# A change to a kernel

A Trainium2 kernel in Tile. Each change is traced through the code before it is run; then its result is given, and at the end why.

## The kernel

This version passes the check below. Lines that stand in the diff are not repeated here, as marked.

~~~python
from collections import deque
from contextlib import ExitStack
import concourse.bass as bass
import concourse.tile as tile
from concourse import bass_isa, mybir
from concourse._compat import with_exitstack
from concourse.masks import make_identity
F32 = mybir.dt.float32
I32 = mybir.dt.int32
U8 = mybir.dt.uint8
AF = mybir.ActivationFunctionType
ALU = mybir.AluOpType
AX = mybir.AxisListType
PSUM = bass.MemoryType.PSUM
DRAM = bass.MemoryType.DRAM
# ... lines 16 to 21 stand in the diff
LN_EPS = 1e-5
COS_EPS = 1e-4
TINY = 1e-37
MAGIC = 1597463007.0
@with_exitstack
def gnn_stack(ctx: ExitStack, tc: tile.TileContext, a: dict, N: int, out: bass.AP):
    nc = tc.nc
    NT = (N + P - 1) // P
    NP = NT * P
    NB = (NP + CH - 1) // CH
    LASTP = N - (NT - 1) * P
    assert LASTP == P - 1
    def bw(b):
        return min(CH, NP - b * CH)
    def tiles_of(b):
        return range(4 * b, min(4 * b + 4, NT))
    const = ctx.enter_context(tc.tile_pool(name="const", bufs=1))
    big = ctx.enter_context(tc.tile_pool(name="big", bufs=1))
    wts = ctx.enter_context(tc.tile_pool(name="wts", bufs=1))
    cols = ctx.enter_context(tc.tile_pool(name="cols", bufs=2))
    mpool = ctx.enter_context(tc.tile_pool(name="mpool", bufs=2))
    work = ctx.enter_context(tc.tile_pool(name="work", bufs=2))
    dram = ctx.enter_context(tc.tile_pool(name="dram", bufs=1, space=DRAM))
    ps_o = ctx.enter_context(tc.tile_pool(name="ps_o", bufs=5, space=PSUM))
    ps_b = ctx.enter_context(tc.tile_pool(name="ps_b", bufs=3, space=PSUM))
    def bank(name):
        return ps_b.tile([P, CH], F32, tag="pb", name=name)
    ident = const.tile([P, P], F32, name="ident")
    make_identity(nc, ident)
    ones = const.tile([P, P], F32, name="ones")
    nc.vector.memset(ones, 1.0)
    ispad = ident[:, P - 1 : P]
    notpad = const.tile([P, 1], F32, name="notpad")
    nc.vector.tensor_scalar(
        notpad, ispad, -1.0, 1.0, ALU.mult, ALU.add
    )
    V = [
        [big.tile([P, D + 1], F32, name=f"v{i}_{t}") for t in range(NT)]
        for i in range(2)
# ... lines 61 to 67 stand in the diff
        return t
    def load_w(name, pool=wts, tag=None):
        src = a[name].rearrange("(h p) n -> p h n", p=P)
        return load("w_" + name, [P, 2, a[name].shape[1]], src, pool, tag)
    w = {}
    def rsqrt(dst, v, n):
        g = cols.tile([P, n], I32, tag="rs_g", name="rs_g")
        nc.vector.tensor_scalar(g, v.bitcast(I32), -0.5, MAGIC, ALU.mult, ALU.add)
        y = g.bitcast(F32)
        vh = cols.tile([P, n], F32, tag="rs_v", name="rs_v")
        nc.vector.tensor_scalar(vh, v, -0.5, None, ALU.mult)
        for k in range(3):
            q = cols.tile([P, n], F32, tag="rs_q", name="rs_q")
            nc.vector.tensor_tensor(q, y, y, ALU.mult)
            nc.vector.tensor_tensor(q, q, vh, ALU.mult)
            z = dst if k == 2 else cols.tile([P, n], F32, tag="rs_y", name="rs_y")
# ... lines 84 to 90 stand in the diff
                nc.tensor.matmul(
                    pr[:, s * D : (s + 1) * D],
                    ac[:, h, s : s + 1].to_broadcast([P, P]),
                    wt[:, h, :],
                    start=(h == 0),
                    stop=(h == 1),
                )
# ... lines 98 to 106 stand in the diff
        wk = load_w("l2_wk", wts, "scratch2")
        bq = load("bq", [P, 2], a["l2_bq"])
        w["v"] = load_w("l2_wvt")
# ... lines 110 to 115 stand in the diff
                nc.tensor.matmul(
                    pg[:, f * D : (f + 1) * D],
                    wq[:, h, f * P : (f + 1) * P],
                    wk[:, h, :],
                    start=(h == 0),
                    stop=(h == 1),
# ... lines 122 to 127 stand in the diff
                nc.tensor.matmul(
                    pu[:, f : f + 1],
                    wk[:, h, f * P : (f + 1) * P],
                    bq[:, h : h + 1],
                    start=(h == 0),
                    stop=(h == 1),
                )
        u = wts.tile([P, 2], F32, tag="u", name="u")
        nc.scalar.copy(u, pu[:, :2])
        w["G"], w["u"] = G, u
# ... lines 138 to 143 stand in the diff
                nc.tensor.matmul(
                    pw[:, f * D : (f + 1) * D],
                    w0t[:, h, f * P : (f + 1) * P],
                    w1[:, h, :],
                    start=(h == 0),
                    stop=(h == 1),
# ... lines 150 to 155 stand in the diff
                nc.tensor.matmul(
                    pw[:, f * D : (f + 1) * D],
                    w1[:, h, f * P : (f + 1) * P],
                    w0t[:, h, :],
                    start=(h == 0),
                    stop=(h == 1),
# ... lines 162 to 173 stand in the diff
        xT = work.tile([P, 2, CH], F32, tag="x4k", name="xT", bufs=2)
        nc.sync.dma_start(
            xT[:, :, :wd],
            a["xT"].rearrange("(h p) n -> p h n", p=P)[:, :, g * CH : g * CH + wd],
        )
        xTs[g] = xT
    def load_x(g):
        for t in tiles_of(g):
            nc.sync.dma_start(V[0][t][:, :D], a["x"][t * P : (t + 1) * P, :])
    def prep0(g):
        wd = bw(g)
        xT = xTs[g]
        ts_ = tiles_of(g)
        ss = cols.tile([P, 2, 4], F32, tag="ss", name="ss")
        if len(ts_) < 4:
            nc.vector.memset(ss, 1.0)
        qks = []
        for k, t in enumerate(ts_):
            pm = bank("pqk")
            for h in range(2):
                nc.tensor.matmul(
                    pm[:, : 2 * H],
                    xT[:, h, k * P : (k + 1) * P],
                    w["qk"][:, h, :],
                    start=(h == 0),
# ... lines 199 to 232 stand in the diff
    masks = {}
    def new_mask(b):
        return mpool.tile([P, NT * CH], U8, tag="mask", name="mask")
    def mask(b, j, n=1):
        wd = bw(b)
        return masks[b][:, j * wd : (j + n) * wd]
    def fetch_mask(b):
        m = new_mask(b)
        nc.sync.dma_start(m[:, : NT * bw(b)], mask_d[b])
# ... lines 242 to 248 stand in the diff
        nc.sync.dma_start(st[:, : 2 * wd], src[:, j * wd : (j + 2) * wd])
        stages[b, j] = st
    def take_adj(b, j):
        wd = bw(b)
        st = stages.pop((b, j))[:, : 2 * wd]
        nc.vector.tensor_scalar(mask(b, j, 2), st, 0, None, ALU.is_gt)
        if j == 0:
            adj_sum[b] = work.tile([P, 2 * CH], I32, tag="acc", name="acc", bufs=1)
            nc.scalar.copy(adj_sum[b][:, : 2 * wd], st)
        else:
            acc = adj_sum[b][:, : 2 * wd]
            nc.vector.tensor_tensor(acc, acc, st, ALU.add)
    anyadj = {}
# ... lines 262 to 268 stand in the diff
        n = len(tiles_of(b))
        pa = bank("pasum")
        for k in range(n):
            nc.tensor.matmul(
                pa[:, k : k + 1],
                af[:, k * P : (k + 1) * P],
                ones[:, :1],
                start=True,
                stop=True,
            )
        am = cols.tile([P, 4], F32, tag="am0", name="am0")
        nc.vector.tensor_scalar(am[:, :n], pa[:, :n], 0.0, 0.5, ALU.is_gt, ALU.mult)
# ... lines 281 to 287 stand in the diff
        return e
    def weights0(b, j):
# ... lines 290 to 297 stand in the diff
            FT[j // 4][:, 0, (j % 4) * P : (j % 4 + 1) * P],
            FT[b][:, 1, :wd],
            start=True,
            stop=True,
        )
        t_ = work.tile([P, CH], F32, tag="a", name="ex", bufs=3)
        nc.scalar.activation(t_[:, :wd], ps[:, :wd], AF.Exp)
        return masked(b, j, t_)
    gq = {}
    def block2(b):
        wd = bw(b)
        g = work.tile([P, 2, CH], F32, tag="x4k", name="gT", bufs=2)
        for o in range(2):
            pm = bank("pgq")
            for h in range(2):
                nc.tensor.matmul(
                    pm[:, :wd],
                    w["G"][:, h, o * P : (o + 1) * P],
                    FT[b][:, h, :wd],
                    start=(h == 0),
                    stop=(h == 1),
                )
            nc.scalar.activation(
                g[:, o, :wd], pm[:, :wd], AF.Identity, bias=w["u"][:, o : o + 1]
            )
            yield
        gm = cols.tile([P, 2], F32, tag="gm", name="gm")
        nc.vector.tensor_reduce(
            gm, g[:, :, :wd], AX.X, ALU.max, apply_absolute_value=True
        )
        nc.vector.tensor_tensor(gm, gm, gm, ALU.mult)
        g1 = cols.tile([P, 1], F32, tag="g1", name="g1")
        nc.vector.tensor_tensor(g1, gm[:, 0:1], gm[:, 1:2], ALU.add)
        yield
        pn = bank("pn")
        nc.tensor.matmul(pn[:, :1], ones, g1, start=True, stop=True)
        yield
        n2 = cols.tile([P, 1], F32, tag="n2", name="n2")
        nc.vector.tensor_scalar(n2, pn[:, :1], TINY, None, ALU.max)
        off = cols.tile([P, 1], F32, tag="off", name="off")
        rsqrt(off, n2, 1)
        nc.vector.tensor_tensor(off, off, n2, ALU.mult)
        nc.vector.tensor_scalar(off, off, -1.0, 80.0, ALU.mult, ALU.add)
        nc.vector.tensor_scalar(off, off, 0.0, None, ALU.min)
        gq[b] = g, off
    def weights2(b, j):
        wd = bw(b)
        g, off = gq[b]
        ps = bank("ps")
        for h in range(2):
            nc.tensor.matmul(
                ps[:, :wd],
                FT[j // 4][:, h, (j % 4) * P : (j % 4 + 1) * P],
                g[:, h, :wd],
                start=(h == 0),
                stop=(h == 1),
            )
        t_ = work.tile([P, CH], F32, tag="a", name="ex", bufs=3)
        nc.scalar.activation(
            t_[:, :wd], ps[:, :wd], AF.Exp, bias=off, scale=1.0 / D**0.5
        )
        return masked(b, j, t_)
    class Gat:
        def __init__(self, key):
            self.row = w["row_" + key]
            self.sd = cols.tile([P, 2, NT], F32, tag="sd", name="sd")
            self.th = cols.tile([P, NT], F32, tag="th", name="th")
            self.rh = cols.tile([P, NT], F32, tag="rh", name="rh")
            self.nrh = cols.tile([P, NT], F32, tag="nrh", name="nrh")
            self.u = {}
        def scores(self, t, x):
            for i in range(2):
                jk = work.tile([P, D], F32, tag="ejunk", name="ejunk", bufs=2)
                nc.vector.tensor_tensor_reduce(
                    jk,
                    x,
                    self.row[:, i, :],
                    1.0,
                    0.0,
                    ALU.mult,
                    ALU.add,
                    self.sd[:, i, t : t + 1],
                )
        def shift(self, n):
            mx = cols.tile([P, 2], F32, tag="mx", name="mx")
            nc.vector.tensor_reduce(mx, self.sd[:, :, :n], AX.X, ALU.max)
            am = cols.tile([P, 2], F32, tag="am", name="am")
            nc.gpsimd.partition_all_reduce(am, mx, P, bass_isa.ReduceOp.max)
            self.nd = cols.tile([P, 1], F32, tag="nd", name="nd")
            self.nc = cols.tile([P, 1], F32, tag="ncs", name="ncs")
            self.ub = cols.tile([P, 1], F32, tag="ub", name="ub")
            nc.vector.tensor_scalar(self.nd, am[:, 1:2], -BETA, None, ALU.mult)
            nc.vector.tensor_tensor(self.nc, am[:, 0:1], am[:, 1:2], ALU.add)
            nc.vector.tensor_scalar(
                self.nc, self.nc, -BETA, 60.0, ALU.mult, ALU.add
            )
            nc.vector.tensor_scalar(self.nc, self.nc, 0.0, None, ALU.min)
            nc.vector.tensor_tensor(self.ub, self.nc, self.nd, ALU.subtract)
        def keys(self, lo, hi):
            d = self.sd[:, 1, lo:hi]
            nc.scalar.activation(self.th[:, lo:hi], d, AF.Exp, bias=self.nd)
            nc.scalar.activation(
                self.rh[:, lo:hi], d, AF.Exp, bias=self.nc, scale=ALPHA
            )
            nc.vector.tensor_scalar(
                self.nrh[:, lo:hi], self.rh[:, lo:hi], -1.0, None, ALU.mult
            )
        def block(self, b):
            wd = bw(b)
            pb = bank("pbc")
            for k, t in enumerate(tiles_of(b)):
                nc.tensor.transpose(
                    pb[:, k * P : (k + 1) * P],
                    self.sd[:, 0, t : t + 1].to_broadcast([P, P]),
                    ident,
                )
            u = work.tile([P, CH], F32, tag="u", name="u", bufs=2)
            nc.scalar.activation(
                u[:, :wd], pb[:, :wd], AF.Exp, bias=self.ub, scale=BETA
            )
            self.u[b] = u
        def weights(self, b, j):
            wd = bw(b)
            t_ = work.tile([P, CH], F32, tag="a", name="re", bufs=3)
            nc.scalar.activation(
                t_[:, :wd],
                self.u[b][:, :wd],
                AF.Relu,
# ... lines 426 to 432 stand in the diff
                self.rh[:, j : j + 1],
                mask(b, j),
                ALU.add,
                ALU.mult,
            )
            return e
    class Sum:
        def __init__(self):
            self.acc = cols.tile([P, D], F32, tag="xsum", name="xsum")
# ... lines 442 to 483 stand in the diff
                nc.vector.tensor_scalar(
                    z_[:, k : k + 1], pos[k][:, D : D + 1], TINY, None, ALU.max
                )
# ... lines 487 to 511 stand in the diff
                    pl[:, k * P : (k + 1) * P],
# ... lines 513 to 604 stand in the diff
                    for k, t in enumerate(ts_):
                        nc.tensor.transpose(
                            pt[:, k * P : (k + 1) * P],
# ... lines 608 to 615 stand in the diff
                L.gat_next.keys(ts_[0], NT)
        elif b == NB - 2 and L.gat_next is not None:
            L.gat_next.shift(ts_[-1] + 1)
# ... lines 619 to 632 stand in the diff
    ]
    for i in range(2):
# ... lines 635 to 643 stand in the diff
                next(pending[0])
                return
            except StopIteration:
                pending.popleft()
    def ahead(L, b):
        if L.is_gat:
            L.gat.block(b)
# ... lines 651 to 732 stand in the diff
def kernel(**inputs):
    import numpy as np
    import concourse.bacc as bacc
    from concourse.bass_utils import run_bass_kernel_spmd
    g = {k: np.asarray(v) for k, v in inputs.items()}
    N = g["x"].shape[0]
    NT = (N + P - 1) // P
    NP = NT * P
    x = np.zeros((NP, D), np.float32)
    x[:N] = g["x"]
    adj = np.zeros((NP, NP), np.int32)
    adj[:N, :N] = g["adj"].T
    nf = NP // CH
    def blocks(cols, n, wd):
        return cols.reshape(NT, P, n, wd).transpose(2, 1, 0, 3).reshape(n, P, NT * wd)
    def acol(v):
        return np.asarray(v).reshape(2, 2, P).transpose(2, 1, 0)
    arrays = {
        "x": x,
        "xT": x.T,
        "adj_a": blocks(adj[:, : nf * CH], nf, CH),
        "adj_z": blocks(adj[:, nf * CH :], 1, NP - nf * CH)[0],
        "l0_wqk": np.concatenate([g["L0_gnn_Wq"].T, g["L0_gnn_Wk"].T], axis=1),
        "l1_w": g["L1_gnn_W"],
        "l1_wt": g["L1_gnn_W"].T,
        "a_1": acol(g["L1_gnn_a"]),
        "l2_wq": g["L2_gnn_Wq"],
        "l2_wk": g["L2_gnn_Wk"],
        "l2_wvt": g["L2_gnn_Wv"].T,
        "l2_bq": g["L2_gnn_bq"].reshape(2, P).T,
        "l2_bv": g["L2_gnn_bv"],
        "l3_w0t": g["L3_gnn_W0"].T,
        "l3_w1": g["L3_gnn_W1"],
        "a_3a": acol(g["L3_gnn_a1"]),
        "l3_w2": g["L3_gnn_W2"],
        "l3_w2t": g["L3_gnn_W2"].T,
        "a_3b": acol(g["L3_gnn_a2"]),
        "l3_w3": g["L3_gnn_W3"],
        "l3_w3t": g["L3_gnn_W3"].T,
        "a_3c": acol(g["L3_gnn_a3"]),
    }
    arrays = {"in_" + k: np.ascontiguousarray(v) for k, v in arrays.items()}
    nc = bacc.Bacc("TRN2", target_bir_lowering=False, num_devices=1)
    aps = {
        k[3:]: nc.dram_tensor(
            k, v.shape, mybir.dt.from_np(v.dtype), kind="ExternalInput"
        ).ap()
        for k, v in arrays.items()
    }
    o = nc.dram_tensor("out_x", g["x"].shape, F32, kind="ExternalOutput").ap()
    with tile.TileContext(nc) as tc:
        gnn_stack(tc, aps, N, o)
    r = run_bass_kernel_spmd(nc, [arrays], core_ids=[0])
    return r.results[0]["out_x"]
~~~

## The check

Each version is built for the chip and then run in the instruction-level simulator with its race detector on. The run must end, and the outputs must be finite and agree with the reference within bounds. A version can fail by a data race, a semaphore race, a deadlock, NaN or inf, wrong values, a read of memory that it has not written, or a refusal by the build. The simulator fills memory that was never written with NaN and refuses most reads of bytes that still belong to an earlier tile. Tile gives a tile its slot at its first write; tiles of one tag take their slots in the order in which the code first writes them, while other ready work may be reordered; a deadlock over slots is found when the kernel is built.

## Change 1, to the kernel above

~~~diff
--- before.py
+++ after.py
@@ -16,6 +16,7 @@
 P = 128
 D = 256
 H = 128
+LA = 2
 CH = 512
 ALPHA = 0.01
 BETA = 1.0 - ALPHA
@@ -61,7 +62,10 @@
     ]
     FT = [big.tile([P, 2, CH], F32, name=f"ft{g}") for g in range(NB)]
     mask_d = [dram.tile([P, NT * bw(b)], U8, name=f"mask_d{b}") for b in range(NB)]
-    x3_d = [dram.tile([P, D], F32, name=f"x3_d{t}") for t in range(NT)]
+    x_d = {
+        k: [dram.tile([P, D], F32, name=f"x{k}_d{t}") for t in range(NT)]
+        for k in ("2", "3c")
+    }
     def load(name, shape, src, pool=wts, tag=None):
         t = pool.tile(shape, F32, tag=tag or name, name=name)
         nc.sync.dma_start(t, src)
@@ -84,7 +88,7 @@
             nc.vector.scalar_tensor_tensor(z, q, 1.5, y, ALU.add, ALU.mult)
             y = z
     def gat_rows(key, wt):
-        ac = load("a_" + key, [P, 2, 2], a["a_" + key])
+        ac = w["a_" + key]
         pr = bank("pr")
         for s in range(2):
             for h in range(2):
@@ -98,9 +102,13 @@
         r = wts.tile([P, 2, D], F32, tag="row_" + key, name="row_" + key)
         nc.scalar.copy(r.rearrange("p s d -> p (s d)"), pr)
         w["row_" + key] = r
+    def load_a(key):
+        w["a_" + key] = load("a_" + key, [P, 2, 2], a["a_" + key])
     def setup1():
         w["1"] = load_w("l1_w")
         wt = load_w("l1_wt", wts, "scratch0")
+        load_a("1")
+        yield
         gat_rows("1", wt)
     def setup2():
         wq = load_w("l2_wq", wts, "scratch1")
@@ -110,6 +118,7 @@
         bv = wts.tile([P, D], F32, tag="bv", name="bv")
         nc.sync.dma_start(bv, a["l2_bv"].partition_broadcast(P))
         w["bv"] = bv
+        yield
         pg = bank("pg")
         for f in range(2):
             for h in range(2):
@@ -122,6 +131,7 @@
                 )
         G = wts.tile([P, 2, D], F32, tag="G", name="G")
         nc.scalar.copy(G.rearrange("p s d -> p (s d)"), pg)
+        yield
         pu = bank("pu")
         for f in range(2):
             for h in range(2):
@@ -138,6 +148,8 @@
     def setup3a():
         w0t = load_w("l3_w0t", wts, "scratch1")
         w1 = load_w("l3_w1", wts, "scratch2")
+        load_a("3a")
+        yield
         pw = bank("pw")
         for f in range(2):
             for h in range(2):
@@ -150,6 +162,8 @@
                 )
         w01 = wts.tile([P, 2, D], F32, tag="w01", name="w01")
         nc.scalar.copy(w01.rearrange("p s d -> p (s d)"), pw)
+        w["3a"] = w01
+        yield
         pw = bank("pwt")
         for f in range(2):
             for h in range(2):
@@ -162,12 +176,18 @@
                 )
         w01t = wts.tile([P, 2, D], F32, tag="scratch0", name="w01t")
         nc.scalar.copy(w01t.rearrange("p s d -> p (s d)"), pw)
-        w["3a"] = w01
+        yield
         gat_rows("3a", w01t)
     def setup3(key, n):
         w[key] = load_w(f"l3_w{n}")
         wt = load_w(f"l3_w{n}t", wts, "scratch1")
+        load_a(key)
+        yield
         gat_rows(key, wt)
+    def setups():
+        for g in (setup1(), setup2(), setup3a(), setup3("3b", 2), setup3("3c", 3)):
+            yield from g
+            yield
     xTs = {}
     def load_xT(g):
         wd = bw(g)
@@ -199,34 +219,41 @@
                     stop=(h == 1),
                 )
             qk = work.tile([P, 2 * H], F32, tag="qk", name="qk", bufs=5)
-            nc.vector.tensor_copy(qk, pm[:, : 2 * H])
-            sq = work.tile([P, H], F32, tag="sq0", name="sq0", bufs=1)
-            nc.scalar.activation(
-                sq, pm[:, :H], AF.Square, accum_out=ss[:, 0, k : k + 1]
-            )
-            s = qk[:, H:]
-            jk = work.tile([P, H], F32, tag="sq1", name="sq1", bufs=1)
-            nc.vector.tensor_tensor_reduce(
-                jk, s, s, 1.0, 0.0, ALU.mult, ALU.add, ss[:, 1, k : k + 1]
-            )
+            if g == 1:
+                nc.scalar.copy(qk, pm[:, : 2 * H])
+            else:
+                nc.vector.tensor_copy(qk, pm[:, : 2 * H])
+            for i in range(2):
+                s = qk[:, i * H : (i + 1) * H]
+                c = ss[:, i, k : k + 1]
+                jk = work.tile([P, H], F32, tag=f"sq{i}", name=f"sq{i}", bufs=1)
+                if g == 0 and i == 1:
+                    nc.vector.tensor_tensor_reduce(
+                        jk, s, s, 1.0, 0.0, ALU.mult, ALU.add, c
+                    )
+                else:
+                    nc.scalar.activation(jk, s, AF.Square, accum_out=c)
             qks.append(qk)
         yield
         sf = ss.rearrange("p i k -> p (i k)")
         nc.vector.tensor_scalar(sf, sf, COS_EPS * COS_EPS, None, ALU.max)
         rn = cols.tile([P, 8], F32, tag="rn", name="rn")
         rsqrt(rn, sf, 8)
-        yield
-        for i in (1, 0):
-            pt = bank("pqkT")
-            for k, t in enumerate(ts_):
+        for k in range(len(ts_)):
+            for i in (1, 0):
                 s = qks[k][:, i * H : (i + 1) * H]
                 c = rn[:, 4 * i + k : 4 * i + k + 1]
                 if i == 0:
                     nc.scalar.mul(s, s, c)
                 else:
                     nc.vector.tensor_scalar(s, s, c, None, ALU.mult)
+        yield
+        for i in (1, 0):
+            pt = bank("pqkT")
+            for k, t in enumerate(ts_):
+                s = qks[k][:, i * H : (i + 1) * H]
                 nc.tensor.transpose(pt[:, k * P : (k + 1) * P], s, ident)
-            if i == 1:
+            if i == 1 and g == 0:
                 nc.vector.tensor_copy(FT[g][:, i, :wd], pt[:, :wd])
             else:
                 nc.scalar.copy(FT[g][:, i, :wd], pt[:, :wd])
@@ -242,7 +269,11 @@
         return m
     adj_sum = {}
     stages = {}
-    def load_adj(b, j):
+    adj_order = deque((b, j) for b in range(NB) for j in range(0, NT, 2))
+    def load_adj():
+        if not adj_order:
+            return
+        b, j = adj_order.popleft()
         wd = bw(b)
         st = work.tile([P, 2 * CH], I32, tag="stage", name="stage", bufs=3)
         src = a["adj_a"][b] if wd == CH else a["adj_z"]
@@ -262,7 +293,7 @@
     def sum_adj(b):
         wd = bw(b)
         acc = adj_sum.pop(b)
-        af = work.tile([P, CH], F32, tag="e", name="af", bufs=4)
+        af = work.tile([P, CH], F32, tag="e", name="af", bufs=5)
         nc.vector.tensor_tensor(
             af[:, :wd], acc[:, :wd], acc[:, wd : 2 * wd], ALU.add
         )
@@ -281,7 +312,7 @@
         anyadj[b] = am
     def masked(b, j, t_):
         wd = bw(b)
-        e = work.tile([P, CH], F32, tag="e", name="e", bufs=4)
+        e = work.tile([P, CH], F32, tag="e", name="e", bufs=5)
         nc.vector.scalar_tensor_tensor(
             e[:, :wd], t_[:, :wd], 0.0, mask(b, j), ALU.add, ALU.mult
         )
@@ -290,8 +321,7 @@
         wd = bw(b)
         if j % 2 == 0:
             take_adj(b, j)
-            if j + 4 < NT:
-                load_adj(b, j + 4)
+            load_adj()
         ps = bank("ps")
         nc.tensor.matmul(
             ps[:, :wd],
@@ -426,7 +456,7 @@
                 bias=self.nrh[:, j : j + 1],
                 scale=self.th[:, j : j + 1],
             )
-            e = work.tile([P, CH], F32, tag="e", name="e", bufs=4)
+            e = work.tile([P, CH], F32, tag="e", name="e", bufs=5)
             nc.vector.scalar_tensor_tensor(
                 e[:, :wd],
                 t_[:, :wd],
@@ -442,42 +472,30 @@
             nc.gpsimd.memset(self.acc, 0.0)
         def add(self, t, x):
             r = LASTP if t == NT - 1 else P
-            nc.gpsimd.tensor_tensor(self.acc[:r], self.acc[:r], x[:r], ALU.add)
+            nc.vector.tensor_tensor(self.acc[:r], self.acc[:r], x[:r], ALU.add)
         def close(self, v):
             pm = bank("pmean")
             nc.tensor.matmul(pm[:, :D], ones, self.acc, start=True, stop=True)
             row = work.tile([P, D], F32, tag="mrow", name="mrow", bufs=1)
             nc.scalar.mul(row, pm[:, :D], 1.0 / N)
             nc.sync.dma_start(v[P - 1 : P, :D], row[P - 1 : P, :])
-    def layernorm(ys, dsts):
-        n = len(ys)
-        st = cols.tile([P, 4, 2], F32, tag="st", name="st")
-        for k, y in enumerate(ys):
-            bn = cols.tile([P, nc.vector.BN_STATS_DIM], F32, tag="bn", name="bn")
-            nc.vector.bn_stats(bn, y)
-            nc.vector.bn_aggr(st[:, k, :], bn)
-        yield
-        v = cols.tile([P, 4], F32, tag="var", name="var")
-        nc.vector.tensor_scalar(v[:, :n], st[:, :n, 1], LN_EPS, None, ALU.add)
-        r = cols.tile([P, 4], F32, tag="rstd", name="rstd")
-        rsqrt(r[:, :n], v[:, :n], n)
-        yield
-        for k, y in enumerate(ys):
-            nc.vector.tensor_scalar(
-                dsts[k], y, st[:, k, 0:1], r[:, k : k + 1], ALU.subtract, ALU.mult
-            )
-    def elu_parts(src):
-        e = work.tile([P, D], F32, tag="elu_e", name="elu_e", bufs=2)
-        nc.vector.tensor_scalar(e, src, 0.0, None, ALU.min)
-        nc.scalar.activation(e, e, AF.Exp)
-        return e
     def finish(L, b, pos):
         cur, nxt = V[L.i % 2], V[(L.i + 1) % 2]
         ts_ = list(tiles_of(b))
+        n = len(ts_)
+        wd = bw(b)
+        st = cols.tile([P, 4, 2], F32, tag="st", name="st")
         ys = []
+        def stats(k):
+            bn = cols.tile([P, nc.vector.BN_STATS_DIM], F32, tag="bn", name="bn")
+            nc.vector.bn_stats(bn, ys[k])
+            nc.vector.bn_aggr(st[:, k, :], bn)
+        def follow(ks, vals):
+            for k in ks:
+                L.sum.add(ts_[k], vals[k])
+                if L.gat_next is not None:
+                    L.gat_next.scores(ts_[k], vals[k])
         if L.key == "0":
-            wd = bw(b)
-            n = len(ts_)
             am = anyadj.pop(b)[:, :n]
             z_ = cols.tile([P, 4], F32, tag="zc", name="zc")
             for k in range(n):
@@ -487,25 +505,25 @@
             c1 = cols.tile([P, 4], F32, tag="c1", name="c1")
             nc.vector.reciprocal(c1[:, :n], z_[:, :n])
             nc.vector.tensor_tensor(c1[:, :n], c1[:, :n], am, ALU.mult)
-            ys = []
             for k in range(n):
                 y = work.tile([P, D], F32, tag="y", name="y", bufs=6)
                 nc.scalar.mul(y, pos[k][:, :D], c1[:, k : k + 1])
                 ys.append(y)
             yield
+            z0 = cols.tile([P, 4], F32, tag="z0", name="z0")
+            nc.vector.tensor_scalar(z0[:, :n], z_[:, :n], 0.1, None, ALU.is_lt)
+            if b == NB - 1:
+                nc.vector.tensor_tensor(
+                    z0[:, n - 1 : n], z0[:, n - 1 : n], notpad, ALU.mult
+                )
             c2 = cols.tile([P, 4], F32, tag="c2", name="c2")
             nc.vector.tensor_scalar(c2[:, :n], am, -1.0, 2.0, ALU.mult, ALU.add)
             for k, t in enumerate(ts_):
                 nc.vector.scalar_tensor_tensor(
                     ys[k], cur[t][:, :D], c2[:, k : k + 1], ys[k], ALU.mult, ALU.add
                 )
-            z0 = cols.tile([P, 4], F32, tag="z0", name="z0")
-            nc.vector.tensor_scalar(z0[:, :n], z_[:, :n], 0.1, None, ALU.is_lt)
-            if b == NB - 1:
-                nc.vector.tensor_tensor(
-                    z0[:, n - 1 : n], z0[:, n - 1 : n], notpad, ALU.mult
-                )
-            yield
+                if k % 2:
+                    yield
             pl = bank("plone")
             for k in range(n):
                 nc.tensor.transpose(
@@ -513,92 +531,117 @@
                     z0[:, k : k + 1].to_broadcast([P, P]),
                     ident,
                 )
+            for k in range(n):
+                stats(k)
+                if k % 2:
+                    yield
             q = P - 32
             m = mask(b, NT - 1)[q:]
             nc.vector.scalar_tensor_tensor(
                 m, pl[q:, :wd], ispad[q:], m, ALU.mult, ALU.add
             )
             nc.sync.dma_start(mask_d[b], masks[b][:, : NT * wd])
-            yield
         else:
             p4 = work.tile([P, 4, D], F32, tag="stage", name="p4", bufs=3)
-            ps_ = [p4[:, k, :] for k in range(4)]
             for k, t in enumerate(ts_):
                 ri = cols.tile([P, 1], F32, tag="ri", name="ri", bufs=4)
                 nc.vector.tensor_scalar(
                     ri, pos[k][:, D : D + 1], TINY, None, ALU.max
                 )
                 nc.vector.reciprocal(ri, ri)
-                nc.scalar.mul(ps_[k], pos[k][:, :D], ri)
-            if L.key == "3c":
+                nc.scalar.mul(p4[:, k, :], pos[k][:, :D], ri)
+            if L.key in x_d:
                 x4 = work.tile([P, 4, D], F32, tag="stage", name="x4", bufs=3)
                 xr = [x4[:, k, :] for k in range(4)]
                 for k, t in enumerate(ts_):
-                    nc.sync.dma_start(xr[k], x3_d[t])
+                    nc.sync.dma_start(xr[k], x_d[L.key][t])
             else:
                 xr = [cur[t][:, :D] for t in ts_]
             yield
-            for k, t in enumerate(ts_):
+            es, pTs = {}, {}
+            def turned(k):
                 pt = bank("ppT")
                 for h in range(2):
                     nc.tensor.transpose(
-                        pt[:, h * P : (h + 1) * P], ps_[k][:, h * P : (h + 1) * P], ident
+                        pt[:, h * P : (h + 1) * P], p4[:, k, h * P : (h + 1) * P], ident
                     )
                 pT = work.tile([P, 2, P], F32, tag="pT", name="pT", bufs=2)
                 nc.vector.tensor_copy(pT.rearrange("p h n -> p (h n)"), pt[:, :D])
-                yield
-                pm = bank("pproj")
-                for h in range(2):
-                    nc.tensor.matmul(
-                        pm[:, :D],
-                        pT[:, h, :],
-                        w[L.w][:, h, :],
-                        start=(h == 0),
-                        stop=(h == 1),
-                    )
-                yield
-                src = pm[:, :D]
+                pTs[k] = pT
+            def projected(k):
                 if L.key == "2":
-                    tb = work.tile([P, D], F32, tag="z", name="tb", bufs=2)
-                    nc.vector.tensor_tensor(tb, src, w["bv"], ALU.add)
-                    src = tb
-                e = elu_parts(src)
+                    src = p4[:, k, :]
+                else:
+                    pm = bank("pproj")
+                    pT = pTs.pop(k)
+                    for h in range(2):
+                        nc.tensor.matmul(
+                            pm[:, :D],
+                            pT[:, h, :],
+                            w[L.w][:, h, :],
+                            start=(h == 0),
+                            stop=(h == 1),
+                        )
+                    src = pm[:, :D]
+                e = work.tile([P, D], F32, tag="elu_e", name="elu_e", bufs=2)
+                nc.vector.tensor_scalar(e, src, 0.0, None, ALU.min)
+                nc.scalar.activation(e, e, AF.Exp)
                 if L.hidden:
-                    z = work.tile([P, D], F32, tag="z", name="z", bufs=2)
-                    nc.vector.tensor_scalar(z, src, 0.0, None, ALU.max)
-                    x = nxt[t][:, :D]
-                    nc.vector.scalar_tensor_tensor(x, e, -1.0, z, ALU.add, ALU.add)
-                    L.sum.add(t, x)
-                    L.gat_next.scores(t, x)
+                    y = work.tile([P, D], F32, tag="y", name="z", bufs=6)
+                    nc.vector.tensor_scalar(y, src, 0.0, None, ALU.max)
                 else:
                     y = work.tile([P, D], F32, tag="y", name="y", bufs=6)
                     nc.vector.scalar_tensor_tensor(
                         y, src, 0.0, xr[k], ALU.max, ALU.add
                     )
-                    nc.vector.scalar_tensor_tensor(y, e, -1.0, y, ALU.add, ALU.add)
-                    ys.append(y)
+                es[k] = e
+                ys.append(y)
+            def activated(k):
+                e, y = es.pop(k), ys[k]
+                x = nxt[ts_[k]][:, :D] if L.hidden else y
+                nc.vector.scalar_tensor_tensor(x, e, -1.0, y, ALU.add, ALU.add)
+                if L.hidden:
+                    follow([k], {k: x})
+                else:
+                    stats(k)
+            for p in range(n + 2):
+                if p >= 2:
+                    activated(p - 2)
+                if 1 <= p <= n:
+                    projected(p - 1)
+                if p < n and L.key != "2":
+                    turned(p)
                 yield
         if not L.hidden:
-            if L.key == "3c":
+            v = cols.tile([P, 4], F32, tag="var", name="var")
+            nc.vector.tensor_scalar(v[:, :n], st[:, :n, 1], LN_EPS, None, ALU.add)
+            r = cols.tile([P, 4], F32, tag="rstd", name="rstd")
+            rsqrt(r[:, :n], v[:, :n], n)
+            yield
+            if L.key in ("1", "3c"):
                 o4 = work.tile([P, 4, D], F32, tag="stage", name="o4", bufs=3)
-                dsts = [o4[:, k, :] for k in range(len(ts_))]
+                dsts = [o4[:, k, :] for k in range(n)]
             else:
                 dsts = [nxt[t][:, :D] for t in ts_]
-            yield from layernorm(ys, dsts)
+            for k, t in enumerate(ts_):
+                nc.vector.tensor_scalar(
+                    dsts[k],
+                    ys[k],
+                    st[:, k, 0:1],
+                    r[:, k : k + 1],
+                    ALU.subtract,
+                    ALU.mult,
+                )
+                if L.key == "3c":
+                    q = LASTP if t == NT - 1 else P
+                    nc.sync.dma_start(out[t * P : t * P + q, :], dsts[k][:q])
+                elif L.key in ("1", "2"):
+                    nc.sync.dma_start(x_d["2" if L.key == "1" else "3c"][t], dsts[k])
+                if k == 1:
+                    yield
             if L.key == "3c":
-                for k, t in enumerate(ts_):
-                    r = LASTP if t == NT - 1 else P
-                    nc.sync.dma_start(out[t * P : t * P + r, :], dsts[k][:r])
                 return
             yield
-            for k, t in enumerate(ts_):
-                L.sum.add(t, dsts[k])
-                if L.gat_next is not None:
-                    L.gat_next.scores(t, dsts[k])
-                if L.key == "2":
-                    nc.sync.dma_start(x3_d[t], dsts[k])
-                if k % 2:
-                    yield
             if L.key == "1":
                 for h in range(2):
                     pt = bank("pxT")
@@ -608,8 +651,25 @@
                             dsts[k][:, h * P : (h + 1) * P],
                             ident,
                         )
-                    nc.scalar.copy(FT[b][:, h, : bw(b)], pt[:, : bw(b)])
-                    yield
+                    nc.scalar.copy(FT[b][:, h, :wd], pt[:, :wd])
+                yield
+                for k, t in enumerate(ts_):
+                    pm = bank("pv")
+                    for h in range(2):
+                        nc.tensor.matmul(
+                            pm[:, :D],
+                            FT[b][:, h, k * P : (k + 1) * P],
+                            w["v"][:, h, :],
+                            start=(h == 0),
+                            stop=(h == 1),
+                        )
+                    nc.vector.tensor_tensor(nxt[t][:, :D], pm[:, :D], w["bv"], ALU.add)
+                    if k % 2:
+                        yield
+                dsts = [nxt[t][:, :D] for t in ts_]
+            for k in range(0, n, 2):
+                follow((k, k + 1), dsts)
+                yield
         if b == NB - 1:
             L.sum.close(nxt[NT - 1])
             if L.gat_next is not None:
@@ -619,14 +679,14 @@
             yield
             L.gat_next.keys(0, ts_[-1] + 1)
     class Layer:
-        def __init__(self, i, key, gat=False, hidden=False, w_=None):
+        def __init__(self, i, key, gat=False, hidden=False):
             self.i, self.key, self.is_gat, self.hidden = i, key, gat, hidden
-            self.w = w_ or key
+            self.w = key
             self.gat = self.gat_next = self.sum = None
     layers = [
         Layer(0, "0"),
         Layer(1, "1", gat=True),
-        Layer(2, "2", w_="v"),
+        Layer(2, "2"),
         Layer(3, "3a", gat=True, hidden=True),
         Layer(4, "3b", gat=True, hidden=True),
         Layer(5, "3c", gat=True),
@@ -635,9 +695,6 @@
         for t in range(NT):
             nc.gpsimd.memset(V[i][t][:, D : D + 1], 1.0)
     pending = deque()
-    setups = deque(
-        [setup1, setup2, setup3a, lambda: setup3("3b", 2), lambda: setup3("3c", 3)]
-    )
     def advance():
         while pending:
             try:
@@ -651,82 +708,103 @@
             yield
         elif L.key == "2":
             yield from block2(b)
+    steps = [(L, b, j) for L in layers for b in range(NB) for j in range(NT)]
+    made = deque()
+    def make(s):
+        if s >= len(steps):
+            return
+        L, b, j = steps[s]
+        if L.is_gat:
+            made.append(L.gat.weights(b, j))
+        else:
+            made.append((weights0 if L.key == "0" else weights2)(b, j))
     w["qk"] = load_w("l0_wqk")
     load_xT(0)
-    load_adj(0, 0)
+    load_xT(1)
+    load_adj()
     load_x(0)
-    load_xT(1)
-    load_adj(0, 2)
+    load_adj()
     masks[0] = new_mask(0)
-    first = [prep0(g) for g in range(NB)]
-    next(first[0])
-    for _ in first[0]:
-        pass
-    next(first[1])
-    for L in layers:
+    prep = [prep0(0), prep0(1)]
+    next(prep[0])
+    next(prep[1])
+    next(prep[0])
+    next(prep[0], None)
+    for s in range(LA):
+        make(s)
+    prep.pop(0)
+    setup = setups()
+    pre = iter(())
+    for s, (L, b, j) in enumerate(steps):
         last = L.key == "3c"
-        for b in range(NB):
+        first = L.key == "0" and b == 0
+        if j == 0:
             pos = [
                 ps_o.tile([P, D + 1], F32, tag="po", name="po") for _ in tiles_of(b)
             ]
-            for j in range(NT):
-                if L.is_gat:
-                    e = L.gat.weights(b, j)
-                else:
-                    e = (weights0 if L.key == "0" else weights2)(b, j)
-                if L.key == "0" and b == 0:
-                    g = j // 4 + 1
-                    if g < NB:
-                        if j % 4 == 0:
-                            load_x(g)
-                            if g + 1 < NB:
-                                load_xT(g + 1)
-                            next(first[g])
-                        elif j % 4 == 1:
-                            for _ in first[g]:
-                                pass
-                        elif j % 4 == 2 and g + 1 < NB:
-                            next(first[g + 1])
-                if L.key == "0" and j == NT - 1:
-                    sum_adj(b)
-                for k in range(len(pos)):
-                    nc.tensor.matmul(
-                        pos[k],
-                        e[:, k * P : (k + 1) * P],
-                        V[L.i % 2][j],
-                        start=(j == 0),
-                        stop=(j == NT - 1),
-                    )
+        if first:
+            g = (j + 4) // 4
+            if g < NB:
+                if j % 4 == 0 and g > 1:
+                    next(prep[0])
+                elif j % 4 == 0:
+                    load_x(1)
+                    load_xT(2)
+                    next(prep[0])
+                    next(prep[0], None)
+                    prep[0] = prep0(2)
+                elif j % 4 == 1 and g > 1:
+                    next(prep[0], None)
+                    prep[0] = prep0(g + 1) if g + 1 < NB else None
+                elif j % 4 == 2 and g + 1 < NB:
+                    load_x(g + 1)
+                    if g + 2 < NB:
+                        load_xT(g + 2)
+                    next(prep[0])
+        make(s + LA)
+        for k in range(len(pos)):
+            nc.tensor.matmul(
+                pos[k],
+                made[0][:, k * P : (k + 1) * P],
+                V[L.i % 2][j],
+                start=(j == 0),
+                stop=(j == NT - 1),
+            )
+        made.popleft()
+        if L.key == "0" and j == NT - 2:
+            sum_adj(b)
+        advance()
+        if L.key == "0" and b < NB - 1:
+            if j == 8:
+                masks[b + 1] = new_mask(b + 1)
+        elif j == 8 and not (last and b == NB - 1):
+            nb = (b + 1) % NB
+            masks[nb] = fetch_mask(nb)
+        if L.key == "0" and b >= 1 and j % 3 == 1:
+            next(setup, None)
+        nl, nb = (L, b + 1)
+        if nb == NB:
+            nl, nb = (None if last else layers[L.i + 1]), 0
+        start = 14 if nl is not None and nl.key == "2" else 20
+        if j == 20:
+            while pending:
                 advance()
-                if L.key == "0" and b < NB - 1:
-                    if j == 8:
-                        masks[b + 1] = new_mask(b + 1)
-                    if j in (22, 24):
-                        load_adj(b + 1, j - 22)
-                elif j == 8 and not (last and b == NB - 1):
-                    nb = (b + 1) % NB
-                    masks[nb] = fetch_mask(nb)
-                if L.key == "0" and b >= 1 and j in (4, 14) and setups:
-                    setups.popleft()()
-                nl, nb = (L, b + 1) if b + 1 < NB else (None if last else layers[L.i + 1], 0)
-                start = 14 if nl is not None and nl.key == "2" else 22
-                if j == 22:
-                    while pending:
-                        advance()
-                if j == start and nl is not None and nl.key != "0":
-                    pre = ahead(nl, nb)
-                if j >= start and nl is not None and nl.key != "0":
-                    next(pre, None)
+        if nl is not None and nl.key != "0":
+            if j == start:
+                pre = ahead(nl, nb)
+            if j >= start:
+                next(pre, None)
+        if j == NT - 1:
             if b == 0 and not last:
                 nl = layers[L.i + 1]
                 L.sum = Sum()
-                while setups and "row_" + nl.key not in w and nl.is_gat:
-                    setups.popleft()()
                 if nl.is_gat:
+                    if nl.key == "1":
+                        while "row_1" not in w:
+                            next(setup)
                     nl.gat = Gat(nl.key)
                     L.gat_next = nl.gat
-            gen = finish(L, b, pos)
-            pending.append(gen)
+            pending.append(finish(L, b, pos))
             advance()
     while pending:
         advance()
~~~

### Trace

1. The hunks, in order.
 - `LA = 2`: a lookahead constant.
 - `x3_d` becomes `x_d` with "2" and "3c", one DRAM tile per row tile.
 - `gat_rows` reads `w["a_"+key]`, written by the new `load_a`; the setups become generators with yields (tags scratch0-2, banks of tag "pb").
 - `prep0`: the copy engine depends on `g`, both squares read `qk`, scaling moves before the second yield, transposes come after it.
 - `load_adj` takes from `adj_order`; tag "e" goes from 4 to 5 slots.
 - `Sum.add` moves to the vector engine; `layernorm` and `elu_parts` are inlined into `finish`; layer 2's projection moves to the end of layer 1 (`pv`).
 - The main loop becomes `steps`/`make`/`made`, with a new prologue that interleaves `prep0(0)` and `prep0(1)`.

2. Sizes. `LASTP == P - 1`, a last block `adj_z` narrower than 512, and `j` values up to at least 24 fit N = 3327, which gives NT = 26 and NB = 7, though N is not printed. Blocks 0 and 1 have four tiles whenever NT is at least 8, which the `j == 20` conditions need. PSUM has 8 banks: `ps_o` takes 5, `ps_b` takes 3 under the single tag "pb", one bank each, as the Trainium skill's 2 KiB bank gives for [P, 512] fp32.

3. Lookahead at a block's end. At j = 24 in layer 0, `make(s + LA)` runs `take_adj(b+1, 0)`, which writes a new "acc" tile (`bufs=1`) before `sum_adj(b)` reads the old one. Does this lock? The copy into the new acc waits for the release of acc(b), which comes after the add in `sum_adj(b)`. That add writes `af`, which in tag "e" follows e(b+1,0). e(b+1,0) needs only the mask, the `ps` matmul and the Exp, none of which read acc. Live "e" tiles are 24, 25, (b+1,0) and af: four of five. Other ready work may pass the waiting copy, so this place closes with slots to spare.

4. Is each weight's input ready two steps early? `Gat.weights(b+1, 0)` at j = 24 reads `self.u[b+1]`, written at j = 20 by `pre = ahead(nl, nb)` followed by `next(pre, None)`. For layer 2, `start = 14` and block2 has four yields, so `gq` is set at j = 18. Keys of the last two tiles come from `finish(NB-1)`, finished at the latest by `while pending` at j = 20 of the next layer, and are used by `make` at j = 22. Masks for the next block exist from j = 8. All of these precede their reads.

5. Setup names. `w["a_1"]` is written before the first yield of setup1 and read after it. At the end of block 0 `while "row_1" not in w: next(setup)` ends on the second call. The remaining generators get nine calls per block for six blocks, more than their yields. `w["v"]` and `w["bv"]` are set in setup2, before layer 1 uses them.

6. Layer 1 and layer 2 values. Layer 1 stores normalised x to `x_d["2"]`, turns it into FT, and writes x·Wv + bv to `nxt`, whose column D keeps its ones. The attention weights sum to one after division by column D, so the bias may be added before the averaging. `follow` sums the projected rows, so the mean row is the projected mean. Layer 2 stores to `x_d["3c"]`, which 3c reads. The algebra holds.

7. The prologue. The calls are `next(prep[0])`, `next(prep[1])`, `next(prep[0])`, `next(prep[0], None)`. By the yields the code order is:
 - A0: four `pqk` banks, four qk tiles, squares for block 0.
 - A1: the same for block 1.
 - B0: rsqrt and scaling of block 0's qk.
 - C0: two `pqkT` banks with the transposes of block 0's qk.
 In the old code A0 was followed by B0 and C0 before `next(first[1])`.

8. Are there enough qk slots? The line `qk = work.tile([P, 2 * H], F32, tag="qk", name="qk", bufs=5)` is unchanged. A0 takes slots 0 to 3 with qk(0,0..3). Each is read last in C0: `nc.tensor.transpose(pt[:, k * P : (k + 1) * P], s, ident)`, once for i = 1 and once for i = 0. None is released before C0's second bank has been written. A1's qk(1,0) takes slot 4. qk(1,1) has no slot until qk(0,0) is released.

9. Could C0 simply be scheduled early, since other ready work may be reordered? B0 can: ss, rn and the rsqrt tiles depend on block 0 alone, and tag "ss" has two slots. C0 needs `bank("pqkT")`, of tag "pb". First writes in that tag follow code order: pqk(0,0..3), pqk(1,0..3), pqkT(i=1), pqkT(i=0). So the transposes' bank comes after pqk(1,3).

10. The three banks by hand. pqk(0,0..3) are each evacuated by `nc.vector.tensor_copy(qk, pm[:, : 2 * H])` and released. pqk(1,0) is evacuated by `nc.scalar.copy` into slot 4 and released. pqk(1,1) is written by its matmuls, and its copy waits for a qk slot. pqk(1,2) and pqk(1,3) take the other two banks, and their copies wait behind qk(1,1) in tag order. All three banks are now held. pqkT(i=1) needs a bank, which needs the copy of pqk(1,1), which needs qk(0,0) released, which needs both of C0's transposes. The cycle is closed.

11. Can anything break it? The squares now read `qk`, so the copy is the only reader of each pm; nothing else frees a bank. `ps_o` is another pool and does not lend banks. One spare bank would not suffice, since qk(0,0) needs both pqkT banks written. No engine choice or timing alters this, because the cycle is made of slot counts: 5 against 8 qk tiles, and 3 banks.

12. Later phases, briefly. At j = 0, `next(prep[0])` and `next(prep[0], None)` finish block 1 before `prep0(2)` starts at j = 2, and from then on one block's qk is live at a time. Only the prologue overlaps two.

13. Weighing. The slot cycle of steps 8 to 11 holds on every schedule, and it lies in the first work of the kernel. The other places examined showed no failure, and nothing else is met sooner. The forecast is a deadlock over the qk slots and the "pb" banks, expected to be reported while the kernel is being scheduled at build, before any value is computed.

Verdict before the run: it deadlocks (chance of passing: 4 in 100).

### Result

The version deadlocked.

~~~text
DeadlockException: Deadlock detected!
Tile xsum_6626 (needed by I-6627, InstMemset from kernel.py::472) is waiting for a slot of tag 'xsum' (without tag= or offset=, a tile's tag is its name) of pool 'cols' (bufs=2); all of that tag's slots are held by xsum_1165, xsum_4002.
Tile qk_325 (needed by I-326, InstTensorCopy from kernel.py::223) is waiting for a slot of tag 'qk' (without tag= or offset=, a tile's tag is its name) of pool 'work' (bufs=5); all of that tag's slots are held by qk_279, qk_288, qk_297, qk_306, qk_316.
Tile pqkT_377 (needed by I-378, InstMatmult from kernel.py::255) is waiting for a slot of tag 'pb' of pool 'ps_b' (bufs=3); all of that tag's slots are held by pqk_322, pqk_331, pqk_340.
Tile xT_615 (needed by I-616, InstDMACopy from kernel.py::195) is waiting for a slot of tag 'x4k' of pool 'work' (bufs=2); all of that tag's slots are held by xT_414, xT_484.
Tile acc_1132 (needed by I-1133, InstTensorCopy from kernel.py::288) is waiting for a slot of tag 'acc' (without tag= or offset=, a tile's tag is its name) of pool 'work' (bufs=1); all of that tag's slots are held by acc_390.
Tile stage_1207 (needed by I-1208, InstDMACopy from kernel.py::280) is waiting for a slot of tag 'stage' (without tag= or offset=, a tile's tag is its name) of pool 'work' (bufs=3); all of that tag's slots are held by stage_1077, stage_1109, stage_1134.
Tile w_l3_w0t_1436 (needed by I-1437, InstDMACopy from kernel.py::71) is waiting for a slot of tag 'scratch1' of pool 'wts' (bufs=1); all of that tag's slots are held by w_l2_wq_1237.
Tile w_l3_w1_1438 (needed by I-1439, InstDMACopy from kernel.py::71) is waiting for a slot of tag 'scratch2' of pool 'wts' (bufs=1); all of that tag's slots are held by w_l2_wk_1239.
If the tiles on a line above must be live at the same time, raise bufs= for their tag or give some of them another tag.
  line 861, in kernel: with tile.TileContext(nc) as tc:
~~~

## Trying a fix

Steps 8 to 10 found it: `qk_325` is qk(1,1), `pqkT_377` block 0's first `pqkT`, and `pqk_322`, `pqk_331`, `pqk_340` hold every bank. Contrary to step 11, one bank suffices, reused after its `FT` copy; a sixth qk slot frees it and keeps the interleaving.

~~~diff
--- before.py
+++ after.py
@@ -219,5 +219,5 @@
                     stop=(h == 1),
                 )
-            qk = work.tile([P, 2 * H], F32, tag="qk", name="qk", bufs=5)
+            qk = work.tile([P, 2 * H], F32, tag="qk", name="qk", bufs=6)
             if g == 1:
                 nc.scalar.copy(qk, pm[:, : 2 * H])
~~~

With six slots, qk(1,0) and qk(1,1) are copied. Two banks wait with pqk(1,2) and pqk(1,3); the third serves both `pqkT` tiles in turn, and block 0's qk slots are then released. The tag grows by 1 KiB per partition. With NT = 26 the printed tiles come to roughly 206 KiB of 208 KiB, so six should fit where eight would not. A space refusal or a fault hidden in later layers is the remaining risk. Chance of passing: 86 in 100.

The patched version passed the check.

The run confirms that six qk slots and one circulating bank open the cycle, and that the tiles fit; it was not run on a chip. That eight "would not" fit stays untested. The patch cures the fault for the check and keeps the interleaved prologue, giving up 1 KiB per partition. Block 1's last two copies still wait for block 0's transposes. `sum_adj(b)` at `j == NT - 2` passed unchanged.

## Why change 1 failed

The deciding rule, from the check's text, is that tiles of one tag are first written in code order: block 0's transposes cannot take a bank ahead of block 1's products.

The unchanged `bufs=5` was safe in the passing kernel because `for _ in first[0]:` finished block 0 before `next(first[1])`, so only one block's qk tiles had to be live at a time.

On a chip. The build stops while the instructions are being ordered, so no program exists and nothing reaches a chip.

The trace in hindsight. The forecast was right, by the reported cause; steps 7 to 10 decide it.

Step 11 is false in "One spare bank would not suffice". The first `pqkT` is copied to `FT` and released, and the second takes that same bank. The patched version passed with three banks and one more qk slot, which frees just one bank before block 0's transposes.

Step 2's N = 3327 is an inference, as it says; steps 4 and 5 count trips with it. Step 3's conclusion that the `acc` tile locks nothing is borne out, since the patched version leaves `sum_adj(b)` where it was and passes.

To carry over. When a change interleaves two generators that share pool tags, count the tiles both keep live against `bufs`, then check whether the operation that would release them needs a later tile of another tag already full.
